# A change to a kernel

A Trainium2 kernel in raw Bass. Each change is traced through the code before it is run; then its result is given, and at the end why.

## The kernel

This version passes the check below. Parts that the changes do not touch are left out, as marked.

~~~python
import concourse.bass as bass
from concourse import mybir
from contextlib import ExitStack
def flamingo_gated_block(nc, x, cT, pack1, wqkv, pack2, w1t, w1s, out):
    fp32, fp32r, u32 = mybir.dt.float32, mybir.dt.float32r, mybir.dt.uint32
    ALU, ACT, AX = mybir.AluOpType, mybir.ActivationFunctionType, mybir.AxisListType
    P, T, D = x.shape
    NH = 16
    HD = D // NH
    NG = 4
    HG = NH // NG
    GP = P // NG
# ... lines 13 to 15 left out
    LN_EPS, TOP_EPS = 1e-5, 1e-9
    T0 = 2
    RB = 4
    NP = T // 2
# ... lines 20 to 22 left out
    with es:
        def sb(name, shape, dt=fp32):
            return es.enter_context(nc.sbuf_tensor(name, shape, dt))
        def sem(name):
            return es.enter_context(nc.semaphore(name))
        xs = sb("xs", [P, T, D])
# ... lines 29 to 31 left out
        wproj = sb("wproj", [D, 3 * D])
        w1 = sb("w1", [D, NE, H2])
        w1l = sb("w1l", [D, NE, H2])
        ident = pk1[:, 0:128]
        head_mask = pk1[:, 128:132]
        row_mask = pk1[:, 132:136]
        bqc, bkc, bvc = pk1[:, 136:137], pk1[:, 137:138], pk1[:, 138:139]
        gates = pk1[:, 139:141]
        wout = pk2[:, 0:128]
        wo_in = pk2[:, 128:384]
        boutb = pk2[:, 384:512]
        bob = pk2[:, 512:640]
        wg_in = pk2[:, 640:648]
        wg_last = pk2[:, 648:656]
        iota8 = pk2[:, 656:664]
        ones_r = sb("ones_r", [P, P], fp32r)
        idle = sb("idle", [P, 512], mybir.dt.bfloat16)
        half_pow = sb("half_pow", [P, T])
        tanh_g = sb("tanh_g", [P, 2])
        wqs = sb("wqs", [D, D])
        bqs = sb("bqs", [D, 1])
        bvl = sb("bvl", [D, P])
        wout_t = sb("wout_t", [D, D])
        woT = sb("woT", [P, 2, D])
        wgT = sb("wgT", [D, NE])
        bob_t = sb("bob_t", [P, D])
        bout_t = sb("bout_t", [P, D])
        stats = sb("stats", [P, T, 6])
# ... lines 60 to 65 stand in the diff
        qk_lo = sb("qk_lo", [D, 2, 2, 2 * P], fp32r)
        q_hi_m = sb("q_hi_m", [D, 2, HG, P], fp32r)
# ... lines 68 to 77 left out
        x1 = sb("x1", [P, T, D])
        stats2 = sb("stats2", [P, 2, 6])
# ... lines 80 to 85 stand in the diff
        x_lo = sb("x_lo", [D, T, P], fp32r)
        lg = sb("lg", [P, T, NE])
# ... lines 88 to 103 left out
        w_hi = sb("w_hi", [D, NE, H2], fp32r)
# ... lines 105 to 113 left out
        ps = es.enter_context(nc.psum_tensor("ps", [P, 8, 512], fp32))
        MXB, SCB, PVB, QKB, AB, VEB = 0, 2, 4, 5, 6, 7
# ... lines 116 to 118 left out
        out_stored = [sem(f"out_stored{n}") for n in range(2)]
        pack1_loaded = sem("pack1_loaded")
# ... lines 121 to 127 stand in the diff
        pe_scores = sem("pe_scores")
        pe_values = sem("pe_values")
# ... lines 130 to 133 left out
        pe_xn2_turned = sem("pe_xn2_turned")
        pe_logits = sem("pe_logits")
        pe_hidden = sem("pe_hidden")
# ... lines 137 to 143 stand in the diff
        act_values = sem("act_values")
        act_attended = sem("act_attended")
        act_xn2 = sem("act_xn2")
        act_logits = sem("act_logits")
        act_router_exp = sem("act_router_exp")
        act_w1_high = sem("act_w1_high")
# ... lines 150 to 153 left out
        dve_v_zeroed = sem("dve_v_zeroed")
        dve_variances = sem("dve_variances")
# ... lines 156 to 162 stand in the diff
        dve_qk_low = sem("dve_qk_low")
        dve_maxima = sem("dve_maxima")
        dve_max_masked = sem("dve_max_masked")
# ... lines 166 to 172 stand in the diff
        dve_part_sums = sem("dve_part_sums")
        dve_gated_sums = sem("dve_gated_sums")
        dve_result = sem("dve_result")
        pool_constants = sem("pool_constants")
        pool_v_ones = sem("pool_v_ones")
# ... lines 178 to 184 stand in the diff
        pool_bias_residual = sem("pool_bias_residual")
        pool_residual = sem("pool_residual")
        block = es.enter_context(nc.Block())
        def bc(ap, n):
            return ap.unsqueeze(2).to_broadcast([ap.shape[0], ap.shape[1], n])
        def rep(ap, n):
# ... lines 191 to 196 stand in the diff
            flat = v_pad[:, :, :].rearrange("p b c -> p (b c)")
# ... lines 198 to 204 stand in the diff
        ROUTE = {EARLY: (2,), EARLY + 1: (3,), EARLY + 2: (4, 5), EARLY + 3: (6,), EARLY + 4: (7,), EARLY + 5: (8,),
                 EARLY + 6: (9, 10), EARLY + 7: (11,)}
        ROUTE_STAGES = 12
        steps = range(-3, T + 3)
        @block.sync
# ... lines 210 to 216 stand in the diff
                sp.dma_start(w1[:, 2 * n:2 * n + 2, :], w1t[:, 2 * n:2 * n + 2, :]).then_inc(w1_loaded[n], 16)
                sp.dma_start(w1l[:, 2 * n:2 * n + 2, :], w1s[:, 2 * n:2 * n + 2, :]).then_inc(w1_loaded[n], 16)
            for t in range(T):
                sp.wait_ge(dve_result, t + 1)
                sp.dma_start(out[t], y[:, t % 2, :]).then_inc(out_stored[t % 2], 16)
            for n in range(2):
                sp.wait_ge(out_stored[n], 16 * (T // 2))
        @block.gpsimd
        def _(pool):
            nc.gpsimd.memset(half_pow[:, :], -0.5).then_inc(pool_constants, 1)
            nc.gpsimd.memset(neg_max[:, :, :], 0.0).then_inc(pool_constants, 1)
            nc.gpsimd.memset(xn2[:, :, D - 1:D], 1.0).then_inc(pool_constants, 1)
            pool.wait_ge(pool_constants, 1)
            def inverse_deviation(n):
# ... lines 231 to 240 stand in the diff
                    pool.wait_ge(pack1_loaded, 16)
                pool.wait_ge(act_qk_high, 2 * p + 1)
                if t >= 2:
                    pool.wait_ge(pe_max_scores, 2 * (t - 1))
                nc.gpsimd.tensor_tensor(k_hi_m[:, t % 2], rep(qk_hi[:, p % 2, 1, c:c + P].bitcast(fp32), HG),
                                        bc(head_mask, P), ALU.mult).then_inc(pool_k_masked, 1)
            def queries_masked(t):
# ... lines 248 to 250 left out
                pool.wait_ge(act_qk_high, 2 * p + 2)
                nc.gpsimd.tensor_tensor(q_hi_m[:, t % 2], rep(qk_hi[:, p % 2, 0, c:c + P].bitcast(fp32), HG),
                                        bc(head_mask, P), ALU.mult).then_inc(pool_q_masked, 1)
                pool.wait_ge(dve_qk_low, 2 * p + 1)
                nc.gpsimd.tensor_tensor(q_lo_m[:, t % 2], rep(qk_lo[:, p % 2, 0, c:c + P].bitcast(fp32), HG),
                                        bc(head_mask, P), ALU.mult).then_inc(pool_q_masked, 1)
            def w1_centred(e):
                pool.wait_ge(w1_loaded[e // 2], 32)
                nc.gpsimd.tensor_tensor(w1[:, e, :], w1[:, e, :], w1l[:, e, :],
                                        ALU.subtract).then_inc(pool_w1_centred, 1)
            def w1_low(e):
                pool.wait_ge(act_w1_high, e + 1)
                nc.gpsimd.tensor_tensor(w_lo[:, e, :], w1[:, e, :], w_hi[:, e, :].bitcast(fp32),
                                        ALU.subtract).then_inc(pool_w1_low, 1)
            def expert_added(t, e):
# ... lines 266 to 268 left out
                nc.gpsimd.tensor_tensor(gacc[:, t % 2, :], gacc[:, t % 2, :], gl[:, e - 1, :],
                                        ALU.add).then_inc(pool_experts_added, 1)
# ... lines 271 to 276 stand in the diff
                                        ALU.mult).then_inc(pool_bias_residual, 1)
                pool.wait_ge(pool_bias_residual, 2 * b + 1)
                nc.gpsimd.tensor_tensor(x1[:, t:t + RB, :], x1[:, t:t + RB, :], bo_share[:, :, :],
                                        ALU.add).then_inc(pool_bias_residual, 1)
# ... lines 281 to 302 stand in the diff
                        expert_added(0, e)
            for t in range(T):
                if t == RB:
                    bias_residual(1)
                for e in range(4 if t == 0 else 1, NE - 2 if t < T - 1 else LAST_ADDED + 1):
# ... lines 308 to 313 stand in the diff
                act.wait_ge(pe_scores, 2 * t + half + 1)
                if t >= 2:
                    act.wait_ge(pe_values, 2 * (t - 2) + half + 1)
                nc.scalar.activation(probs[:, t % 2, 2 * half:2 * half + 2, :], ps[:, SCB:SCB + 2, :],
                                     ACT.Exp).then_inc(act_probs, 1)
            def logits_out(t):
                act.wait_ge(pe_logits, t + 1)
                nc.scalar.copy(lg[:, t, :], ps[:, AB, 0:NE]).then_inc(act_logits, 1)
            def router_exp(b):
                act.wait_ge(dve_routed, ROUTE_STAGES * b + 2)
# ... lines 324 to 338 stand in the diff
                    act.wait_ge(dve_v_zeroed, 1)
                if p >= 2:
                    act.wait_ge(pe_values, 4 * (p - 1))
                nc.scalar.copy(v_heads(4 * (p % 2), 4)[:, :, :, 0:HD],
                               ps[:, AB, 0:2 * P].rearrange("p (b k c) -> p b k c", b=4,
                                                            c=HD)).then_inc(act_v, 1)
            def sigmoid(n):
                if n >= 3:
                    act.wait_ge(dve_gated, 2 * (n - 2))
                for k, e in enumerate(((0, 2),) if n < LAST else ((0, 1), (1, 2))):
                    act.wait_ge(pe_hidden, n + 1 + k)
                    b = 2 * (n % 3)
                    nc.scalar.activation(sig[:, n % 3, e[0]:e[1], :], ps[:, b + e[0]:b + e[1], HH:H2],
                                         ACT.Sigmoid).then_inc(act_sigmoids, 1)
            def hidden_out(t):
# ... lines 354 to 356 left out
                nc.scalar.copy(gT[:, t % 2, :, :], ps[:, 6, 0:2 * P]).then_inc(act_gated, 1)
# ... lines 358 to 397 stand in the diff
                    if t >= 2:
                        act.wait_ge(pe_attention_out, t - 1)
                    nc.scalar.copy(attT[:, t % 2, :], ps[:, AB, 0:P]).then_inc(act_attended, 1)
                if on(i - 2):
                    t = i - 2
# ... lines 403 to 409 stand in the diff
                    sigmoid(0)
                if i == T:
                    sigmoid(3)
                if i == T + 1:
                    sigmoid(5)
                if i == T + 2:
                    sigmoid(6)
            for n in range(EARLY, T * PAIRS):
                sigmoid(n)
# ... lines 419 to 424 left out
        def _(dve):
# ... lines 426 to 430 left out
            def statistics(n):
                tiles = range(GROUPS[n], GROUPS[n + 1])
                dve.wait_ge(x_loaded[n > 0], 16)
                for t in tiles:
                    last = nc.vector.bn_stats(stats[:, t, :], xs[:, t, :])
                link(last)
                for t in tiles:
                    last = nc.vector.bn_aggr(mv[:, t, :], stats[:, t, :])
                link(last)
# ... lines 440 to 449 stand in the diff
                dve.wait_ge(act_qk_high, 2 * (p + 1))
# ... lines 451 to 457 stand in the diff
                dve.wait_ge(pe_max_scores, 2 * t + half + 1)
                if half == 0 and t >= 2:
                    dve.wait_ge(pe_maxima_turned, t - 1)
                if half == 0 and t == 0:
                    dve.wait_ge(pool_constants, 3)
                nm = neg_max[:, t % 2, :].rearrange("p (g c) -> p g c", g=NG)
                nc.vector.tensor_reduce(nm[:, 2 * half:2 * half + 2, 0:HG],
                                        ps[:, MXB:MXB + 2, :].rearrange("p g (r j) -> p g r j", r=HG),
                                        AX.X, ALU.max, negate=True).then_inc(dve_maxima, 1)
            def route(b, stages):
                t0 = RB * b
                L = lg[:, t0:t0 + RB, :]
                for k in stages:
                    if k > 0:
                        dve.wait_ge(dve_routed, ROUTE_STAGES * b + k)
                    if k == 0:
                        dve.wait_ge(act_logits, t0 + RB)
                        last = nc.vector.tensor_reduce(lmax[:, :], L, AX.X, ALU.max)
                    elif k == 1:
                        last = nc.vector.tensor_tensor(lsub[:, :, :], L, bc(lmax[:, :], NE), ALU.subtract)
                    elif k == 2:
                        dve.wait_ge(act_router_exp, b + 1)
                        if b:
                            link(nc.vector.tensor_scalar(lsub[:, :, :], pe8[:, :, :], -1.0, 1.0, ALU.mult, ALU.add))
                            link(nc.vector.reciprocal(lsub[:, :, :], lsub[:, :, :]))
                            link(nc.vector.tensor_tensor(pe8[:, :, :], pe8[:, :, :], lsub[:, :, :], ALU.mult))
                        last = nc.vector.tensor_reduce(psum8[:, :], pe8[:, :, :], AX.X, ALU.add)
                    elif k == 3:
                        last = nc.vector.reciprocal(prec8[:, :], psum8[:, :])
                    elif k == 4:
                        last = nc.vector.tensor_tensor(pr8[:, :, :], pe8[:, :, :], bc(prec8[:, :], NE), ALU.mult)
                    elif k == 5:
                        for n in range(RB):
                            last = nc.vector.max(top8[:, n, :], pr8[:, n, :])
                    elif k == 6:
                        for n in range(RB):
                            nc.vector.max_index(idx8[:, n, :], top8[:, n, :], pr8[:, n, :])
                        last = nc.vector.tensor_tensor(s2[:, :], top8[:, :, 0], top8[:, :, 1], ALU.add)
                    elif k == 7:
                        nc.vector.tensor_copy(idxf[:, :, :], idx8[:, :, 0:2])
                        last = nc.vector.tensor_scalar(s2[:, :], s2[:, :], TOP_EPS, None, ALU.add)
                    elif k == 8:
                        for n in range(2):
                            nc.vector.tensor_tensor(eq8[:, n, :, :], rep(iota8, RB), bc(idxf[:, :, n], NE),
                                                    ALU.is_equal)
                        last = nc.vector.reciprocal(r2[:, :], s2[:, :])
                    elif k == 9:
                        last = nc.vector.tensor_tensor(w2[:, :, :], top8[:, :, 0:2], bc(r2[:, :], 2), ALU.mult)
                    elif k == 10:
                        nc.vector.tensor_tensor(scomb[:, t0:t0 + RB], w2[:, :, 0], w2[:, :, 1], ALU.add)
                        for n in range(2):
                            last = nc.vector.tensor_tensor(eq8[:, n, :, :], eq8[:, n, :, :], bc(w2[:, :, n], NE),
                                                           ALU.mult)
                    else:
                        last = nc.vector.tensor_tensor(comb[:, t0:t0 + RB, :], eq8[:, 0, :, :], eq8[:, 1, :, :],
                                                       ALU.add)
                    last.then_inc(dve_routed, 1)
            def gated(n):
# ... lines 516 to 518 left out
                for e in (2 * (n % PAIRS), 2 * (n % PAIRS) + 1):
# ... lines 520 to 531 left out
                    nc.vector.scalar_tensor_tensor(dst, ps[:, 2 * (n % 3) + e % 2, 0:HH], comb[:, t, e:e + 1],
                                                   sig[:, n % 3, e % 2, :], ALU.mult,
                                                   ALU.mult).then_inc(dve_gated, 1)
                    if n == LAST and e == NE - 2:
                        dve.wait_ge(pool_experts_added, (NE - 3) * t + LAST_ADDED)
                        dve.wait_ge(dve_part_sums, T)
                        nc.vector.tensor_tensor(gb[:, :], gb[:, :], gacc[:, t % 2, :],
                                                ALU.add).then_inc(dve_part_sums, 1)
                if n == LAST - 1 or (n < LAST and n % PAIRS == PAIRS - 1):
                    dve.wait_ge(dve_gated, 2 * (n + 1))
                    nc.vector.tensor_tensor(gb[:, :], gl[:, e - 2, :], gl[:, e - 1, :],
                                            ALU.add).then_inc(dve_part_sums, 1)
            def experts_sum(t):
                if t >= 2:
                    dve.wait_ge(pe_gated_turned, t - 1)
                if t < T - 1:
                    dve.wait_ge(dve_part_sums, t + 1)
                    dve.wait_ge(pool_experts_added, (NE - 3) * (t + 1))
                    nc.vector.tensor_tensor(gsum[:, t % 2, :], gb[:, :], gacc[:, t % 2, :],
                                            ALU.add).then_inc(dve_gated_sums, 1)
                else:
                    dve.wait_ge(dve_part_sums, T + 1)
                    link(nc.vector.tensor_tensor(gb[:, :], gb[:, :], gl[:, NE - 3, :], ALU.add))
                    dve.wait_ge(dve_gated, NE * T)
                    nc.vector.tensor_tensor(gsum[:, t % 2, :], gb[:, :], gl[:, NE - 2, :],
                                            ALU.add).then_inc(dve_gated_sums, 1)
            def result(t):
# ... lines 559 to 563 left out
                nc.vector.tensor_tensor(y[:, t % 2, :], ps[:, 7, 0:D], x1[:, t, :], ALU.add).then_inc(dve_result, 1)
# ... lines 565 to 594 stand in the diff
                    if t == 0:
                        dve.wait_ge(pool_residual, 1)
                    nc.vector.tensor_tensor(x1[:, t, :], ps[:, VEB, 0:D], x1[:, t, :], ALU.add).then_inc(dve_x1, 1)
                    dve.wait_ge(dve_x1, t + 1)
                    link(nc.vector.bn_stats(stats2[:, t % 2, :], x1[:, t, :]))
# ... lines 600 to 607 stand in the diff
                    route(0, range(2, 8))
                if i == 0:
# ... lines 610 to 615 stand in the diff
                    o = ps[:, VEB, 0:2 * P].rearrange("p (k c) -> p k c", c=GP)[:, :, 0:2 * (HD + 1)].rearrange(
# ... lines 617 to 621 left out
                    nc.vector.tensor_tensor(att[:, t % 2, :].rearrange("p (k h c) -> p k h c", h=2, c=HD),
                                            o[:, :, :, 0:HD],
                                            rd.unsqueeze(3).to_broadcast([P, NH // 2, 2, HD]),
                                            ALU.mult).then_inc(dve_attended, 1)
                if on(i + 1):
# ... lines 627 to 630 left out
                    nc.vector.tensor_tensor(max_m[:, t % 2, :, :], rep(ps[:, VEB, 0:P], HG), bc(row_mask, P),
# ... lines 632 to 640 stand in the diff
                if i == T:
# ... lines 642 to 661 stand in the diff
                    gated(0)
# ... lines 663 to 671 left out
            for n in range(EARLY, T * PAIRS):
# ... lines 673 to 679 left out
                elif n % PAIRS == PAIRS - 1 and EARLY < n < LAST:
# ... lines 681 to 684 left out
        @block.tensor
# ... lines 686 to 705 stand in the diff
                last.then_inc(pe_v_projected, 1)
            def max_scores(t, half):
                n = 2 * t + half
                p, c = t // 2, P * (t % 2)
                if half == 0:
                    pe.wait_ge(act_qk_high, 2 * (p + 1))
                    pe.wait_ge(pool_k_masked, t + 1)
                if n >= 1:
                    pe.wait_ge(dve_maxima, n)
                for g in (2 * half, 2 * half + 1):
                    r = slice(GP * g, GP * (g + 1))
                    last = mm(ps[:, MXB + g % 2, :], qk_hi[r, p % 2, 0, c:c + P], k_hi_m[r, t % 2, :, :], start=True,
                              stop=True)
                last.then_inc(pe_max_scores, 1)
            def scores(t, half):
# ... lines 721 to 724 left out
                if half == 0:
                    pe.wait_ge(pool_q_masked, 2 * (t + 1))
                    pe.wait_ge(dve_qk_low, 2 * (p + 1))
                    if t == 0:
                        pe.wait_ge(dve_ones, 1)
                gs = [(ps[:, SCB + g % 2, :], slice(GP * g, GP * (g + 1))) for g in (2 * half, 2 * half + 1)]
                for o, r in gs:
                    mm(o, qk_hi[r, p % 2, 1, c:c + P], q_hi_m[r, t % 2, :, :], start=True, stop=False)
                for o, r in gs:
                    mm(o, qk_hi[r, p % 2, 1, c:c + P], q_lo_m[r, t % 2, :, :], start=False, stop=False)
                for o, r in gs:
                    mm(o, qk_lo[r, p % 2, 1, c:c + P], q_hi_m[r, t % 2, :, :], start=False, stop=False)
                if half == 0:
                    pe.wait_ge(dve_max_masked, t + 1)
                for o, r in gs:
                    last = mm(o, ones_r[r, :], max_m[r, t % 2, :, :], start=False, stop=True)
                last.then_inc(pe_scores, 1)
            def weighted(t, half):
                pe.wait_ge(act_probs, 2 * t + half + 1)
                if half == 0:
                    pe.wait_ge(act_v, t // 2 + 1)
# ... lines 746 to 749 left out
                for gp in range(2):
                    for r in range(HG):
                        last = mm(ps[GP * r:GP * (r + 1), PVB, P * gp:P * (gp + 1)], v_slot(t, half, HG * gp + r),
                                  probs[:, t % 2, 2 * half + gp, P * r:P * (r + 1)], start=(half == 0 and gp == 0),
# ... lines 754 to 762 stand in the diff
                if j == 0:
                    pe.wait_ge(dve_x_low, t + 1)
# ... lines 765 to 774 left out
                for e in (2 * j, 2 * j + 1):
                    o = ps[:, 2 * (n % 3) + e % 2, :]
                    mm(o, x_hi[:, t, :], w_hi[:, e, :], start=True, stop=False)
                    mm(o, x_hi[:, t, :], w_lo[:, e, :], start=False, stop=False)
                    last = mm(o, x_lo[:, t, :], w_hi[:, e, :], start=False, stop=True)
                    if n == LAST and e % 2 == 0:
                        last.then_inc(pe_hidden, 1)
# ... lines 782 to 787 stand in the diff
                    last = mm(ps[:, 7, 0:D], gT[:, t % 2, k, :], woT[:, k, :], start=(k == 0), stop=(k == 1))
                last.then_inc(pe_ffn_out, 1)
            def turn(t):
                pe.wait_ge(dve_gated_sums, t + 1)
                if t == 0:
                    pe.wait_ge(act_logits, T)
                else:
                    pe.wait_ge(act_gated, t)
# ... lines 796 to 817 stand in the diff
                    if on(i):
                        pe.wait_ge(dve_max_masked, i + 1)
                    mm(ps[:, VEB, 0:D], attT[:, t % 2, :], wout_t[:, :], start=True,
                       stop=True).then_inc(pe_attention_out, 1)
                if on(i - 1):
# ... lines 823 to 842 stand in the diff
                    t = i - 1
# ... lines 844 to 848 left out
                    for k in range(2):
                        last = nc.tensor.transpose(ps[:, VEB, P * k:P * (k + 1)],
                                                   o_sb[:, t % 2, P * k:P * (k + 1)], ident)
                    last.then_inc(pe_values_turned, 1)
                if on(i):
                    weighted(i, 0)
                if on(i + 1):
                    t = i + 1
                    pe.wait_ge(dve_maxima, 2 * (t + 1))
                    if t == 1:
                        pe.wait_ge(dve_bout_scaled, 1)
# ... lines 860 to 879 stand in the diff
                if i == T:
                    experts(3)
                if on(i - 2):
                    t = i - 2
                    if on(i - 1):
# ... lines 885 to 891 stand in the diff
                if i == T + 1:
# ... lines 893 to 903 left out
def kernel(**inputs):
# ... lines 905 to 909 left out
    T, P, D = x.shape
# ... lines 911 to 933 left out
    w1t = W1.transpose(2, 0, 1).copy()
    w1t[127] = b1
    w1s = np.broadcast_to(W1[:, :, 127][None], (D, NE, H2)).copy()
# ... lines 937 to 953 left out
~~~

## The check

Each version is built for the chip and then run in the instruction-level simulator with its race detector on. The run must end, and the outputs must be finite and agree with the reference within bounds. A version can fail by a data race, a semaphore race, a deadlock, NaN or inf, wrong values, a read of memory that it has not written, or a refusal by the build. The simulator fills memory that was never written with NaN and refuses most reads of bytes that still belong to an earlier tile.

## Change 1, to the kernel above

~~~diff
--- before.py
+++ after.py
@@ -60,6 +60,7 @@
         mv = sb("mv", [P, T, 2])
         var_eps = sb("var_eps", [P, T])
         rstd = sb("rstd", [P, T])
+        shift = sb("shift", [P, T])
         xn = sb("xn", [P, 4, D])
         xT = sb("xT", [D, 2, 2 * P])
         qk_hi = sb("qk_hi", [D, 2, 2, 2 * P], fp32r)
@@ -80,6 +81,7 @@
         mv2 = sb("mv2", [P, 2, 2])
         var2 = sb("var2", [P, 2])
         rstd2 = sb("rstd2", [P, 2])
+        shift2 = sb("shift2", [P, 2])
         xn2 = sb("xn2", [P, 2, D])
         xn2T = sb("xn2T", [D, 2, P])
         x_hi = sb("x_hi", [D, T, P], fp32r)
@@ -121,7 +123,8 @@
         pack2_loaded = sem("pack2_loaded")
         wqkv_loaded = sem("wqkv_loaded")
         pe_xn_turned = sem("pe_xn_turned")
-        pe_projected = sem("pe_projected")
+        pe_keys = sem("pe_keys")
+        pe_queries = sem("pe_queries")
         pe_v_projected = sem("pe_v_projected")
         pe_max_scores = sem("pe_max_scores")
         pe_maxima_turned = sem("pe_maxima_turned")
@@ -137,7 +140,11 @@
         pe_gated_turned = sem("pe_gated_turned")
         pe_ffn_out = sem("pe_ffn_out")
         act_tanh = sem("act_tanh")
+        act_xn = sem("act_xn")
         act_xT = sem("act_xT")
+        act_normed2 = sem("act_normed2")
+        act_out_weights = sem("act_out_weights")
+        act_ffn_weights = sem("act_ffn_weights")
         act_qk_high = sem("act_qk_high")
         act_v = sem("act_v")
         act_probs = sem("act_probs")
@@ -156,7 +163,7 @@
         dve_wq_scaled = sem("dve_wq_scaled")
         dve_bq_scaled = sem("dve_bq_scaled")
         dve_ones = sem("dve_ones")
-        dve_out_weights = sem("dve_out_weights")
+        dve_v_bias = sem("dve_v_bias")
         dve_bout_scaled = sem("dve_bout_scaled")
         dve_ffn_weights = sem("dve_ffn_weights")
         dve_xn = sem("dve_xn")
@@ -166,7 +173,6 @@
         dve_attended = sem("dve_attended")
         dve_x1 = sem("dve_x1")
         dve_variance2 = sem("dve_variance2")
-        dve_xn2 = sem("dve_xn2")
         dve_x_low = sem("dve_x_low")
         dve_routed = sem("dve_routed")
         dve_gated = sem("dve_gated")
@@ -178,7 +184,9 @@
         pool_rstd = sem("pool_rstd")
         pool_k_masked = sem("pool_k_masked")
         pool_q_masked = sem("pool_q_masked")
+        pool_shift = sem("pool_shift")
         pool_rstd2 = sem("pool_rstd2")
+        pool_shift2 = sem("pool_shift2")
         pool_w1_centred = sem("pool_w1_centred")
         pool_w1_low = sem("pool_w1_low")
         pool_experts_added = sem("pool_experts_added")
@@ -191,6 +199,10 @@
             return ap.unsqueeze(1).to_broadcast([ap.shape[0], n, ap.shape[1]])
         def on(t):
             return 0 <= t < T
+        def queries_bank(p):
+            return SCB + 1 if p == 0 else QKB
+        def xn_bank(p):
+            return PVB if p == 0 else QKB
         def v_heads(b, n):
             return v_pad[:, b:b + n, 0:256].rearrange("p b (k c) -> p b k c", c=GP)
         def v_slot(t, half, k):
@@ -198,7 +210,8 @@
             at = (t % 4) * 2 * VB + 256 * half + GP * k
             return flat[:, at:at + GP]
         GROUPS = (0, T0, 2 * T0, T)
-        FILL = (16, 4, 8, 4)
+        FILL = (12, 4, 8, 6)
+        REST = 3
         LAST = T * PAIRS - 1
         LAST_ADDED = 3
         EARLY = 7
@@ -210,7 +223,6 @@
         def _(sp):
             sp.dma_start(xs[:, 0:T0], x[:, 0:T0]).then_inc(x_loaded[0], 16)
             sp.dma_start(pk1[:, :], pack1).then_inc(pack1_loaded, 16)
-            sp.dma_start(wproj[:, :], wqkv).then_inc(wqkv_loaded, 16)
             sp.dma_start(xs[:, T0:T], x[:, T0:T]).then_inc(x_loaded[1], 16)
             sp.dma_start(pk2[:, :], pack2).then_inc(pack2_loaded, 16)
             for n in range(PAIRS):
@@ -231,10 +243,14 @@
                 g = slice(GROUPS[n], GROUPS[n + 1])
                 pool.wait_ge(dve_variances, n + 1)
                 nc.gpsimd.tensor_tensor(rstd[:, g], var_eps[:, g], half_pow[:, g], ALU.pow).then_inc(pool_rstd, 1)
+                if n:
+                    pool.wait_ge(pool_rstd, n + 1)
+                    nc.gpsimd.tensor_tensor(shift[:, g], mv[:, g, 0], rstd[:, g], ALU.mult).then_inc(pool_shift, 1)
+                    pool.wait_ge(pool_shift, 2 * n - 1)
+                    nc.gpsimd.tensor_scalar(shift[:, g], shift[:, g], -1.0, None, ALU.mult).then_inc(pool_shift, 1)
             inverse_deviation(0)
             pool.wait_ge(dve_v_zeroed, 1)
             nc.gpsimd.memset(v_heads(0, 8)[:, :, :, HD:HD + 1], 1.0).then_inc(pool_v_ones, 1)
-            inverse_deviation(1)
             def keys_masked(t):
                 p, c = t // 2, P * (t % 2)
                 if t == 0:
@@ -271,6 +287,8 @@
             def bias_residual(b):
                 t = RB * b
                 pool.wait_ge(dve_routed, ROUTE_STAGES * (b + 1))
+                if b == 0:
+                    pool.wait_ge(act_ffn_weights, 2)
                 if b:
                     pool.wait_ge(pool_bias_residual, 2 * b)
                 nc.gpsimd.tensor_tensor(bo_share[:, :, :], rep(bob_t[:, :], RB), bc(scomb[:, t:t + RB], D),
@@ -281,22 +299,29 @@
             for i in steps:
                 if on(i + 1):
                     queries_masked(i + 1)
-                if i == 0:
-                    pool.wait_ge(dve_bout_scaled, 1)
-                    nc.gpsimd.tensor_tensor(x1[:, :, :], xs[:, :, :], rep(bout_t[:, :], T),
-                                            ALU.add).then_inc(pool_residual, 1)
+                if on(i):
+                    w1_centred(i)
+                if on(i + 2):
+                    keys_masked(i + 2)
+                if i == -2:
+                    inverse_deviation(1)
+                if i == -1:
+                    inverse_deviation(2)
                 if on(i - 2):
                     t = i - 2
                     pool.wait_ge(dve_variance2, t + 1)
                     nc.gpsimd.tensor_tensor(rstd2[:, t % 2:t % 2 + 1], var2[:, t % 2:t % 2 + 1],
                                             half_pow[:, 0:1], ALU.pow).then_inc(pool_rstd2, 1)
-                if on(i + 2):
-                    keys_masked(i + 2)
-                if i == -2:
-                    inverse_deviation(2)
+                    pool.wait_ge(pool_rstd2, t + 1)
+                    nc.gpsimd.tensor_scalar(shift2[:, t % 2:t % 2 + 1], mv2[:, t % 2, 0:1],
+                                            rstd2[:, t % 2:t % 2 + 1], -1.0, ALU.mult,
+                                            ALU.mult).then_inc(pool_shift2, 1)
                 if on(i):
-                    w1_centred(i)
                     w1_low(i)
+                if i == 0:
+                    pool.wait_ge(dve_bout_scaled, 1)
+                    nc.gpsimd.tensor_tensor(x1[:, :, :], xs[:, :, :], rep(bout_t[:, :], T),
+                                            ALU.add).then_inc(pool_residual, 1)
                 if i == T:
                     bias_residual(0)
                     for e in range(1, 4):
@@ -308,6 +333,7 @@
                     expert_added(t, e)
         @block.scalar
         def _(act):
+            act.dma_start(wproj[:, :], wqkv).then_inc(wqkv_loaded, 16)
             act.dma_start(cts[:, 0:T0], cT[:, 0:T0]).then_inc(ctx_loaded[0], 16)
             act.dma_start(cts[:, T0:T], cT[:, T0:T]).then_inc(ctx_loaded[1], 16)
             def exp(t, half):
@@ -324,15 +350,27 @@
                 nc.scalar.activation(pe8[:, :, :], lsub[:, :, :],
                                      ACT.Sigmoid if b else ACT.Exp).then_inc(act_router_exp, 1)
             def high_parts(p):
-                act.wait_ge(pe_projected, p + 1)
                 if p == 0:
+                    act.wait_ge(pe_keys, 1)
                     act.wait_ge(pack1_loaded, 16)
-                    act.wait_ge(dve_bq_scaled, 1)
+                else:
+                    act.wait_ge(pe_queries, p + 1)
                 if p >= 2:
                     act.wait_ge(pe_scores, 4 * (p - 1))
-                for k in (1, 0):
-                    nc.scalar.activation(qk_hi[:, p % 2, k, :], ps[:, QKB, 2 * k * P:2 * (k + 1) * P], ACT.Identity,
-                                         bias=(bqs[:, :], bkc)[k]).then_inc(act_qk_high, 1)
+                nc.scalar.activation(qk_hi[:, p % 2, 1, :], ps[:, QKB, 2 * P:4 * P], ACT.Identity,
+                                     bias=bkc).then_inc(act_qk_high, 1)
+                if p == 0:
+                    act.wait_ge(pe_queries, 1)
+                    act.wait_ge(dve_bq_scaled, 1)
+                nc.scalar.activation(qk_hi[:, p % 2, 0, :], ps[:, queries_bank(p), 0:2 * P], ACT.Identity,
+                                     bias=bqs[:, :]).then_inc(act_qk_high, 1)
+            def normalized(t):
+                if t in GROUPS:
+                    act.wait_ge(pool_shift, 2 * GROUPS.index(t))
+                if t >= 4:
+                    act.wait_ge(pe_xn_turned, t // 2 - 1)
+                nc.scalar.activation(xn[:, t % 4, :], xs[:, t, :], ACT.Identity, bias=shift[:, t:t + 1],
+                                     scale=rstd[:, t:t + 1]).then_inc(act_xn, 1)
             def values_in(p):
                 act.wait_ge(pe_v_projected, p + 1)
                 if p == 0:
@@ -358,40 +396,62 @@
             for i in steps:
                 if on(i):
                     exp(i, 0)
+                if i % 2 == 0 and on(i + 2):
+                    high_parts((i + 2) // 2)
+                    values_in((i + 2) // 2)
+                if i % 2 == 1 and on(i + 3):
+                    p = (i + 3) // 2
+                    act.wait_ge(pe_xn_turned, p + 1)
+                    if p >= 2:
+                        act.wait_ge(pe_queries, p - 1)
+                    nc.scalar.copy(xT[:, p % 2, :], ps[:, xn_bank(p), 0:2 * P]).then_inc(act_xT, 1)
                 if on(i - 1):
                     t = i - 1
                     act.wait_ge(pe_values, 2 * (t + 1))
                     if t >= 2:
                         act.wait_ge(pe_values_turned, t - 1)
                     nc.scalar.copy(o_sb[:, t % 2, :], ps[:, PVB, 0:2 * P]).then_inc(act_values, 1)
+                if i == T:
+                    sigmoid(1)
                 if on(i - 3):
                     logits_out(i - 3)
-                if i == T:
-                    sigmoid(1)
-                if i % 2 == 0 and on(i + 2):
-                    high_parts((i + 2) // 2)
-                    values_in((i + 2) // 2)
                 if i == -2:
+                    normalized(2)
+                    normalized(3)
                     nc.scalar.activation(tanh_g[:, :], gates, ACT.Tanh).then_inc(act_tanh, 1)
+                if i == -1:
+                    act.wait_ge(pack2_loaded, 16)
+                    act.wait_ge(act_tanh, 1)
+                    nc.scalar.activation(wout_t[:, :], wout, ACT.Copy,
+                                         scale=tanh_g[:, 0:1]).then_inc(act_out_weights, 1)
+                    nc.scalar.activation(woT[:, :, :].rearrange("p k d -> p (k d)"), wo_in, ACT.Copy,
+                                         scale=tanh_g[:, 1:2]).then_inc(act_ffn_weights, 1)
+                    nc.scalar.activation(bob_t[:, :], bob, ACT.Copy,
+                                         scale=tanh_g[:, 1:2]).then_inc(act_ffn_weights, 1)
+                if i >= 0 and on(i + 4):
+                    normalized(i + 4)
                 if on(i):
+                    act.wait_ge(pool_w1_centred, i + 1)
+                    nc.scalar.copy(w_hi[:, i, :], w1[:, i, :]).then_inc(act_w1_high, 1)
                     exp(i, 1)
                 if i == T - 2:
                     router_exp(0)
                 if i == T - 1:
                     nc.scalar.activation(table[:, :], tanh_g[:, 0:1], ACT.Sigmoid)
-                if on(i):
-                    act.wait_ge(pool_w1_centred, i + 1)
-                    nc.scalar.copy(w_hi[:, i, :], w1[:, i, :]).then_inc(act_w1_high, 1)
                 if i == T:
                     sigmoid(2)
                 if i == T + 1:
                     sigmoid(4)
-                if i % 2 == 1 and on(i + 3):
-                    p = (i + 3) // 2
-                    act.wait_ge(pe_xn_turned, p + 1)
-                    if p >= 2:
-                        act.wait_ge(pe_projected, p - 1)
-                    nc.scalar.copy(xT[:, p % 2, :], ps[:, QKB, 0:2 * P]).then_inc(act_xT, 1)
+                if on(i - 2):
+                    t = i - 2
+                    act.wait_ge(pool_shift2, t + 1)
+                    if t == 0:
+                        act.wait_ge(pool_constants, 3)
+                    if t >= 2:
+                        act.wait_ge(pe_xn2_turned, t - 1)
+                    nc.scalar.activation(xn2[:, t % 2, 0:D - 1], x1[:, t, 0:D - 1], ACT.Identity,
+                                         bias=shift2[:, t % 2:t % 2 + 1],
+                                         scale=rstd2[:, t % 2:t % 2 + 1]).then_inc(act_normed2, 1)
                 if on(i - 1):
                     t = i - 1
                     act.wait_ge(pe_attended_turned, t + 1)
@@ -403,7 +463,6 @@
                     act.wait_ge(pe_xn2_turned, t + 1)
                     if t >= 2:
                         act.wait_ge(pe_logits, t - 1)
-                        act.wait_ge(dve_x_low, t - 1)
                     nc.scalar.copy(xn2T[:, t % 2, :], ps[:, AB, 0:P]).then_inc(act_xn2, 1)
                     nc.scalar.copy(x_hi[:, t, :], ps[:, AB, 0:P]).then_inc(act_xn2, 1)
                 if i == T - 1:
@@ -440,10 +499,8 @@
                 nc.vector.tensor_scalar(var_eps[:, tiles[0]:tiles[-1] + 1], mv[:, tiles[0]:tiles[-1] + 1, 1],
                                         LN_EPS, None, ALU.add).then_inc(dve_variances, 1)
             def normalized(t):
-                if t in GROUPS:
-                    dve.wait_ge(pool_rstd, 1 + GROUPS.index(t))
-                if t >= 4:
-                    dve.wait_ge(pe_xn_turned, t // 2 - 1)
+                if t == 0:
+                    dve.wait_ge(pool_rstd, 1)
                 nc.vector.tensor_scalar(xn[:, t % 4, :], xs[:, t, :], mv[:, t, 0:1], rstd[:, t:t + 1],
                                         ALU.subtract, ALU.mult).then_inc(dve_xn, 1)
             def low_parts(p):
@@ -451,7 +508,8 @@
                 if p >= 2:
                     dve.wait_ge(pe_scores, 4 * (p - 1))
                 for k in range(2):
-                    nc.vector.scalar_tensor_tensor(qk_lo[:, p % 2, k, :], ps[:, QKB, 2 * k * P:2 * (k + 1) * P],
+                    nc.vector.scalar_tensor_tensor(qk_lo[:, p % 2, k, :],
+                                                   ps[:, (queries_bank(p), QKB)[k], 2 * k * P:2 * (k + 1) * P],
                                                    (bqs[:, :], bkc)[k], qk_hi[:, p % 2, k, :].bitcast(fp32),
                                                    ALU.add, ALU.subtract).then_inc(dve_qk_low, 1)
             def maxima(t, half):
@@ -565,30 +623,25 @@
             nc.vector.memset(idle[:, :], 0.0).then_inc(dve_idle_zeroed, 1)
             nc.vector.memset(v_pad[:, :, :], 0.0).then_inc(dve_v_zeroed, 1)
             statistics(0)
+            normalized(0)
+            normalized(1)
             dve.wait_ge(wqkv_loaded, 16)
             nc.vector.tensor_scalar(wqs[:, :], wproj[:, 0:D], SCALE, None, ALU.mult).then_inc(dve_wq_scaled, 1)
-            normalized(0)
-            normalized(1)
             dve.wait_ge(pack1_loaded, 16)
             nc.vector.tensor_scalar(bqs[:, :], bqc, SCALE, None, ALU.mult).then_inc(dve_bq_scaled, 1)
+            statistics(1)
             nc.vector.tensor_scalar(ones_r[:, :], ident, 0.0, 1.0, ALU.mult, ALU.add).then_inc(dve_ones, 1)
+            dve.wait_ge(dve_ones, 1)
+            nc.vector.tensor_scalar(bvl[:, :], ones_r[:, :].bitcast(fp32), bvc, None, ALU.mult).then_inc(dve_v_bias, 1)
             dve.wait_ge(dve_bq_scaled, 1)
             for i in steps:
+                if on(i - 3):
+                    t = i - 3
+                    dve.wait_ge(act_xn2, 2 * (t + 1))
+                    nc.vector.tensor_tensor(x_lo[:, t, :], ps[:, AB, 0:P], x_hi[:, t, :].bitcast(fp32),
+                                            ALU.subtract).then_inc(dve_x_low, 1)
                 if on(i + 1):
                     maxima(i + 1, 0)
-                if i == 0:
-                    dve.wait_ge(pack2_loaded, 16)
-                    dve.wait_ge(act_tanh, 1)
-                    nc.vector.tensor_scalar(wout_t[:, :], wout, tanh_g[:, 0:1], None,
-                                            ALU.mult).then_inc(dve_out_weights, 1)
-                    nc.vector.tensor_scalar(bvl[:, :], ones_r[:, :].bitcast(fp32), bvc, None,
-                                            ALU.mult).then_inc(dve_out_weights, 1)
-                if i == 1:
-                    nc.vector.tensor_scalar(woT[:, :, :].rearrange("p k d -> p (k d)"), wo_in, tanh_g[:, 1:2], None,
-                                            ALU.mult).then_inc(dve_ffn_weights, 1)
-                    nc.vector.tensor_scalar(bob_t[:, :], bob, tanh_g[:, 1:2], None,
-                                            ALU.mult).then_inc(dve_ffn_weights, 1)
-                    nc.vector.tensor_tensor(wgT[:, :], wg_in, wg_last, ALU.subtract).then_inc(dve_ffn_weights, 1)
                 if on(i - 2):
                     t = i - 2
                     dve.wait_ge(pe_attention_out, t + 1)
@@ -600,8 +653,6 @@
                     link(nc.vector.bn_aggr(mv2[:, t % 2, :], stats2[:, t % 2, :]))
                     nc.vector.tensor_scalar(var2[:, t % 2:t % 2 + 1], mv2[:, t % 2, 1:2], LN_EPS, None,
                                             ALU.add).then_inc(dve_variance2, 1)
-                if i == -2:
-                    statistics(1)
                 if on(i + 1):
                     maxima(i + 1, 1)
                 if i == T - 1:
@@ -610,6 +661,7 @@
                     dve.wait_ge(pe_value_bias, 1)
                     nc.vector.scalar_tensor_tensor(bout_t[:, :], boutb, tanh_g[:, 0:1], ps[:, VEB, 0:D], ALU.mult,
                                                    ALU.add).then_inc(dve_bout_scaled, 1)
+                    nc.vector.tensor_tensor(wgT[:, :], wg_in, wg_last, ALU.subtract).then_inc(dve_ffn_weights, 1)
                 if on(i - 1):
                     t = i - 1
                     dve.wait_ge(pe_values_turned, t + 1)
@@ -632,9 +684,7 @@
                                             ALU.mult).then_inc(dve_max_masked, 1)
                 if i % 2 == 0 and on(i + 2):
                     low_parts((i + 2) // 2)
-                if i == -2:
-                    normalized(2)
-                    normalized(3)
+                if i == -1:
                     statistics(2)
                 if i == T - 1:
                     route(0, range(8, ROUTE_STAGES))
@@ -642,20 +692,6 @@
                     gated(1)
                 if i == T + 1:
                     gated(4)
-                if on(i - 2):
-                    t = i - 2
-                    dve.wait_ge(pool_rstd2, t + 1)
-                    if t >= 2:
-                        dve.wait_ge(pe_xn2_turned, t - 1)
-                    nc.vector.tensor_scalar(xn2[:, t % 2, 0:D - 1], x1[:, t, 0:D - 1], mv2[:, t % 2, 0:1],
-                                            rstd2[:, t % 2:t % 2 + 1], ALU.subtract, ALU.mult).then_inc(dve_xn2, 1)
-                if on(i + 4) and i >= 0:
-                    normalized(i + 4)
-                if on(i - 3):
-                    t = i - 3
-                    dve.wait_ge(act_xn2, 2 * (t + 1))
-                    nc.vector.tensor_tensor(x_lo[:, t, :], xn2T[:, t % 2, :], x_hi[:, t, :].bitcast(fp32),
-                                            ALU.subtract).then_inc(dve_x_low, 1)
                 if i == T - 2:
                     route(0, range(0, 2))
                 if i == T - 1:
@@ -686,20 +722,23 @@
         def _(pe):
             mm = nc.tensor.matmul
             def project(p):
-                pe.wait_ge(act_xT, p + 1)
                 if p < 2:
                     pe.wait_ge(ctx_loaded[p], 16)
+                if p >= 1:
+                    pe.wait_ge(act_xT, p + 1)
                 c0 = cts[:, 2 * p:2 * p + 2, :].rearrange("d t p -> d (t p)")
-                mm(ps[:, QKB, 2 * P:4 * P], wproj[:, D:2 * D], c0, start=True, stop=True)
+                mm(ps[:, QKB, 2 * P:4 * P], wproj[:, D:2 * D], c0, start=True, stop=True).then_inc(pe_keys, 1)
                 if p == 0:
                     pe.wait_ge(dve_wq_scaled, 1)
-                mm(ps[:, QKB, 0:2 * P], wqs[:, :], xT[:, p % 2, :], start=True, stop=True).then_inc(pe_projected, 1)
-                if p >= 3:
-                    pe.wait_ge(act_logits, 2 * p - 4)
+                    pe.wait_ge(act_xT, p + 1)
+                mm(ps[:, queries_bank(p), 0:2 * P], wqs[:, :], xT[:, p % 2, :], start=True,
+                   stop=True).then_inc(pe_queries, 1)
+                if p == 1:
+                    pe.wait_ge(act_v, 1)
                 elif p == 2:
                     pe.wait_ge(act_attended, 1)
-                elif p == 1:
-                    pe.wait_ge(act_v, 1)
+                elif p >= 3:
+                    pe.wait_ge(dve_x_low, 2 * p - 4)
                 for n in range(2):
                     last = mm(ps[:, AB, n * P:(n + 1) * P], cts[:, 2 * p + n, :], wproj[:, 2 * D:3 * D], start=True,
                               stop=True)
@@ -754,9 +793,10 @@
                                   stop=(half == 1 and gp == 1))
                 last.then_inc(pe_values, 1)
             def logits(t):
-                pe.wait_ge(act_xn2, 2 * (t + 1))
+                pe.wait_ge(dve_x_low, t + 1)
+                pe.wait_ge(act_v, min((t + 3) // 2 + 2, NP))
                 if t == 0:
-                    pe.wait_ge(dve_ffn_weights, 3)
+                    pe.wait_ge(dve_ffn_weights, 1)
                 mm(ps[:, AB, 0:NE], xn2T[:, t % 2, :], wgT[:, :], start=True, stop=True).then_inc(pe_logits, 1)
             def experts(n):
                 t, j = n // PAIRS, n % PAIRS
@@ -782,6 +822,8 @@
                 last.then_inc(pe_hidden, 1)
             def down(t):
                 pe.wait_ge(act_gated, t + 1)
+                if t == 0:
+                    pe.wait_ge(act_ffn_weights, 2)
                 if t >= 1:
                     pe.wait_ge(dve_result, t)
                 for k in range(2):
@@ -796,22 +838,35 @@
                 for k in range(2):
                     last = nc.tensor.transpose(ps[:, 6, P * k:P * (k + 1)], gsum[:, t % 2, P * k:P * (k + 1)], ident)
                 last.then_inc(pe_gated_turned, 1)
-            def keep_busy(n):
+            def keep_busy(n, bank):
                 for _ in range(n):
-                    mm(ps[:, VEB, :], idle[:, 0:P], idle[:, :], start=True, stop=True)
+                    mm(ps[:, bank, :], idle[:, 0:P], idle[:, :], start=True, stop=True)
             pe.wait_ge(dve_idle_zeroed, 1)
-            keep_busy(FILL[0])
+            keep_busy(FILL[0], VEB)
             pe.wait_ge(pack1_loaded, 16)
             pe.wait_ge(wqkv_loaded, 16)
             for i in steps:
                 if on(i + 1):
                     max_scores(i + 1, 0)
                 if i == -1:
-                    keep_busy(FILL[2])
+                    keep_busy(FILL[2], VEB)
                 if i == T:
                     experts(1)
                 if on(i):
                     scores(i, 0)
+                if i % 2 == 0 and on(i + 2):
+                    project((i + 2) // 2)
+                if i % 2 == 1 and on(i + 3):
+                    p = (i + 3) // 2
+                    if p == 0:
+                        pe.wait_ge(dve_xn, 2)
+                    else:
+                        pe.wait_ge(act_xn, 2 * p)
+                        pe.wait_ge(dve_qk_low, 2 * p)
+                    for n in range(2):
+                        last = nc.tensor.transpose(ps[:, xn_bank(p), n * P:(n + 1) * P], xn[:, (2 * p + n) % 4, :],
+                                                   ident)
+                    last.then_inc(pe_xn_turned, 1)
                 if on(i - 2):
                     t = i - 2
                     pe.wait_ge(act_attended, t + 1)
@@ -823,20 +878,19 @@
                     weighted(i - 1, 1)
                 if on(i - 3):
                     logits(i - 3)
-                if on(i + 1):
-                    max_scores(i + 1, 1)
-                if i == -1:
-                    keep_busy(FILL[3])
                 if i == T:
                     experts(2)
                 if i == T + 1:
                     experts(4)
-                if i % 2 == 0 and on(i + 2):
-                    project((i + 2) // 2)
+                if on(i + 1):
+                    max_scores(i + 1, 1)
+                if i == -1:
+                    keep_busy(FILL[3], VEB)
                 if on(i):
                     scores(i, 1)
                 if i == 0:
-                    pe.wait_ge(dve_out_weights, 2)
+                    pe.wait_ge(act_out_weights, 1)
+                    pe.wait_ge(dve_v_bias, 1)
                     pe.wait_ge(dve_max_masked, 1)
                     mm(ps[:, VEB, 0:D], bvl[:, :], wout_t[:, :], start=True, stop=True).then_inc(pe_value_bias, 1)
                 if on(i - 1):
@@ -860,20 +914,10 @@
                     elif t >= 2:
                         pe.wait_ge(dve_attended, t - 1)
                     nc.tensor.transpose(ps[:, VEB, 0:P], neg_max[:, t % 2, :], ident).then_inc(pe_maxima_turned, 1)
-                if i % 2 == 1 and on(i + 3):
-                    p = (i + 3) // 2
-                    pe.wait_ge(dve_xn, 2 * p + 2)
-                    if p >= 1:
-                        pe.wait_ge(dve_qk_low, 2 * p)
-                    for n in range(2):
-                        last = nc.tensor.transpose(ps[:, QKB, n * P:(n + 1) * P], xn[:, (2 * p + n) % 4, :], ident)
-                    last.then_inc(pe_xn_turned, 1)
-                    if p == 0:
-                        keep_busy(FILL[1])
                 if on(i - 1):
                     t = i - 1
                     pe.wait_ge(dve_attended, t + 1)
-                    pe.wait_ge(act_v, min(i // 2 + 2, NP) if i >= 0 else 1)
+                    pe.wait_ge(act_v, min(i // 2 + 2, NP))
                     if t >= 2:
                         pe.wait_ge(act_logits, t - 1)
                     nc.tensor.transpose(ps[:, AB, 0:P], att[:, t % 2, :], ident).then_inc(pe_attended_turned, 1)
@@ -885,7 +929,9 @@
                         pe.wait_ge(act_attended, i)
                     else:
                         pe.wait_ge(act_logits, t)
-                    pe.wait_ge(dve_xn2, t + 1)
+                    if on(i):
+                        keep_busy(REST, AB)
+                    pe.wait_ge(act_normed2, t + 1)
                     nc.tensor.transpose(ps[:, AB, 0:P], xn2[:, t % 2, :], ident).then_inc(pe_xn2_turned, 1)
                 if i == T - 1:
                     experts(0)
~~~

### Trace

1. Hunks in order.
 - New SBUF tiles `shift` and `shift2`.
 - `pe_projected` is split into `pe_keys` and `pe_queries`. `act_xn`, `act_normed2`, `act_out_weights`, `act_ffn_weights`, `dve_v_bias`, `pool_shift` and `pool_shift2` are added; `dve_xn2` and `dve_out_weights` are removed.
 - `queries_bank` (3 for p=0, else 5) and `xn_bank` (4 for p=0, else 5); FILL and REST change.
 - The `wproj` load moves from the SP queue to ACT.
 - Pool: shifts for groups 1 and 2, a new step order, `shift2`, the residual moved later.
 - ACT: `high_parts` split, `normalized(t)` for tiles 2 to 7, weight scalings, xn2 normalization, the xT copy moved up in the step.
 - DVE: loses those jobs; `x_lo` now reads bank AB.
 - PE: `project`, `logits`, `down` and `keep_busy` altered; the xn transposes moved up in the step; `keep_busy(REST, AB)` added.

2. Pool shift counts. GROUPS is (0,2,4,T), and RB=4 with route blocks 0 and 1 gives T=8, NP=4. For n=1, `pool_rstd` is awaited at 2, the first product brings `pool_shift` to 1, `pool.wait_ge(pool_shift, 2 * n - 1)` waits 1, and the negation brings 2. For n=2 the values are 3 and 4. ACT waits `2 * GROUPS.index(t)`: 2 for tile 2, 4 for tile 4. The counts match, and `mv` is covered by `dve_variances`.

3. Banks for p=0. The xn transposes go to bank 4, keys to bank 5, queries to bank 3. Could `scores(0,0)` overwrite bank 3 before it is read? Its `pe.wait_ge(dve_qk_low, 2 * (p + 1))` waits 2, after the DVE's `low_parts(0)`, which itself waits on both ACT reads. Bank 4 is next written by `weighted(0,0)`, which waits on `act_probs`, issued on ACT after a later `act_v` wait chain; the xT copy is earlier still, and the query projection waited on `act_xT`. Nothing open here.

4. Banks for p=1. The transposes into bank 5 wait `dve_qk_low` at 2, so the readers of the first keys have finished. `project(1)` waits `act_xT` at 2 before writing keys beside the turned xn. That is ordered.

5. Bank AB with the new `x_lo` read. The DVE waits `act_xn2` at 2(t+1), so both ACT copies are complete, and the next PE writers wait: `logits(t)` on `dve_x_low` t+1, and `project(3)` at i=4 on `dve_x_low` 2, when turned tiles are 0 and 1. `keep_busy(REST, AB)` follows `pe.wait_ge(act_attended, i)`, so the bank's last reader is done. At i=4, `logits(1)` waits `act_v` at min(4,4)=4, so the V copy is complete. No collision is found.

6. xn2 path. Could the DVE overwrite `mv2` for t+2 while Pool computes `shift2` for t? The DVE waits `pe_attention_out` t+3, issued by PE in step t+4; PE's step t+2 already waited `act_normed2` t+1, which follows `pool_shift2` t+1. This chain also protects `var2`, `rstd2` and `shift2`.

7. Operands. The new Pool operations use SBUF only, as the Trainium skill's GPSIMD page requires. The ACT scale and bias operands are [P,1] columns, as "ScalarE: Activation LUTs" allows. `x_lo` has one PSUM input. All legal.

8. Start-up order, i=-3 to -1. At i=-3 PE waits `dve_xn` 2, the DVE's two preamble tiles, and turns p=0; ACT copies to xT. At i=-2 ACT runs `high_parts(0)` (`act_qk_high` 1, 2), `values_in(0)`, then `normalized(2)` and `normalized(3)`. Pool at i=-2 does `keys_masked(0)`, which needs `act_qk_high` 1, then `inverse_deviation(1)`; the DVE's `statistics(1)` is in its preamble. So `act_xn` reaches 2. At i=-1 PE's p=(−1+3)//2=1 waits `act_xn` 2, satisfied. ACT's xT copy for p=1 then proceeds, as do the weight scalings. `i >= 0` is false, so no tile is normalized.

9. Step i=0. PE: `max_scores(1,0)`, `scores(0,0)`, `project(1)`. ACT: `exp(0,0)`, `high_parts(1)`, `values_in(1)`, then `normalized(4)`, since i+4=4. It waits `pool_shift` 4 (Pool step -1, fed by the DVE's `statistics(2)` at its step -1) and `pe_xn_turned` 4//2-1=1. `act_xn` becomes 3. Then `act_w1_high` needs `pool_w1_centred` 1, and Pool issues that before `keys_masked(2)`. The step completes.

10. Step i=1. Is tile 5 ready when PE needs it? PE has p=(1+3)//2=2 and executes `pe.wait_ge(act_xn, 2 * p)`, i.e. 4. Only ACT's `normalized` increments `act_xn`: tiles 2, 3 and 4 so far, value 3. The fourth increment is `normalized(5)`, called in ACT's step i=1 by `if i >= 0 and on(i + 4)`.

11. Where does ACT stand in that step? Its order is `exp(1,0)`, then `if i % 2 == 1 and on(i + 3)` with `act.wait_ge(pe_xn_turned, p + 1)`, i.e. 3, then the o_sb copy, and only later `normalized(i + 4)`. `pe_xn_turned` is 2 after p=0 and p=1; the third increment is attached to the transposes standing behind PE's wait of step 10. So ACT waits for PE's p=2 transposes, and PE waits for ACT's `normalized(5)`, which sits behind ACT's own wait.

12. Could some other instruction break the cycle? Before the change, the xT copy and the transposes stood near the end of the step and the DVE normalized tile i+4 by itself, so the DVE could reach tile 5. Now both waits are on ACT and PE. The Trainium skill's architecture page gives each engine its own instruction stream, and "PSUM" calls ScalarE's queue strict FIFO, so ACT cannot pass its wait. TensorE's reorder moves only weight loads and cannot produce ACT's increment. The ACT loop between `for i in steps:` and the `act_normed2` lines stands wholly in the diff, directly after `hidden_out`, and holds no other call of `normalized`. The cycle closes on every schedule.

13. Remaining places, briefly. `down` and `bias_residual(0)` wait `act_ffn_weights` 2, and ACT increments it twice. `logits(0)` waits `dve_ffn_weights` 1, incremented once. The value bias waits `act_out_weights` 1 and `dve_v_bias` 1. None of these fails earlier.

14. Weighing. No earlier race, unwritten read or illegal operand was found through i=0. At i=1 ACT stands at `pe_xn_turned` >= 3 with value 2, and PE at `act_xn` >= 4 with value 3. This circular wait does not depend on timing. The forecast is a deadlock.

Verdict before the run: it deadlocks (chance of passing: 3 in 100).

### Result

The version deadlocked.

~~~text
DeadlockException: Deadlock detected!
simulate(): machine quiescent with 9 timeline(s) still parked — deadlock:
  Core 0: PE waits for ACT, ACT waits for PE.
  Core 0: PE is stuck at I-1395 (EventSemaphore, just before kernel.py:867): act_xn (Sem131) is 3 and must be >= 4. ACT I-396 (Activation, kernel.py:372) would add 1, but comes 3 instructions after I-391, where ACT is stuck; 2 more instructions would add to it.
  Core 0: ACT is stuck at I-391 (EventSemaphore, just before kernel.py:407): pe_xn_turned (Sem113) is 2 and must be >= 3. PE I-1397 (Matmult, kernel.py:867) would add 1, but comes 2 instructions after I-1395, where PE is stuck; 1 more instruction would add to it.
  Core 0: DVE is stuck at I-772 (TensorReduce, kernel.py:522): pe_max_scores (Sem117) is 5 and must be >= 6. PE I-1409 (Matmult, kernel.py:756) would add 1, but comes 12 instructions after I-1395, where PE is stuck; 10 more instructions would add to it.
  Core 0: SP is stuck at I-65 (DMACopy, kernel.py:233): dve_result (Sem169) is 0 and must be >= 1. DVE I-1051 (TensorTensor, kernel.py:622) would add 1, but comes 163 instructions after I-772, where DVE is stuck; 7 more instructions would add to it.
  Core 0: PL is stuck at I-137 (TensorTensor, kernel.py:279): act_w1_high (Sem144) is 1 and must be >= 2. ACT I-398 (TensorCopy, kernel.py:435) would add 1, but comes 4 instructi
~~~

## Trying a fix

Steps 10 and 11 found it: PE's `act_xn` at 3 of 4 lacks `normalized(5)`, while ACT's `pe_xn_turned` at 2 of 3 is the p=2 wait in front of that call. This repair puts the normalization before the xT wait, which also serves p=3.

~~~diff
--- before.py
+++ after.py
@@ -400,4 +400,6 @@
                     high_parts((i + 2) // 2)
                     values_in((i + 2) // 2)
+                if i >= 0 and on(i + 4):
+                    normalized(i + 4)
                 if i % 2 == 1 and on(i + 3):
                     p = (i + 3) // 2
@@ -429,6 +431,4 @@
                     nc.scalar.activation(bob_t[:, :], bob, ACT.Copy,
                                          scale=tanh_g[:, 1:2]).then_inc(act_ffn_weights, 1)
-                if i >= 0 and on(i + 4):
-                    normalized(i + 4)
                 if on(i):
                     act.wait_ge(pool_w1_centred, i + 1)
~~~

At i=1 tile 5 brings `act_xn` to 4 before ACT waits for p=2; at i=3 tile 7 brings it to 6. The moved call waits only for `pool_shift` 4 from Pool's step -1 and for turns 1 or 2, all issued earlier. No count or space changes. The remaining risk is a later race, mainly in bank AB, that the deadlock hid. Chance of passing: 82 in 100.

The patched version passed the check.

The pass confirms that tile 5 ahead of the p=2 wait, and tile 7 ahead of the p=3 wait, opens the circle; the patched version was not run on a chip. The patch cures the order and adds no wait. It keeps the change, but at even steps, where no xT copy waits, the normalization also moves ahead of the `o_sb` copy.

## Why change 1 failed

The deciding rule is in the code: each wait precedes the other's increment in its own queue. By the Trainium skill's "PSUM", ScalarE's queue is strict FIFO, and by its TensorE page only weight loads are pulled ahead. A chip would hang as well; not run there.

In the first kernel the DVE ran `normalized(i + 4)`, and its queue did not stand behind the xT copy, so tile 5 could be made while ACT waited.

The trace in hindsight. The forecast of a deadlock was right, and steps 10 and 11 decided it. Step 12 goes too far where it says that the ACT loop "holds no other call of `normalized`": `normalized(2)` and `normalized(3)` stand there at i=-2, but step 10 had already counted both. Step 2 took T=8 from the use of RB=4, since the shapes are left out. The message agrees: after the missing increment, 2 more would add to `act_xn` (tiles 6 and 7) and 1 more to `pe_xn_turned` (p=3). Its stuck DVE wait on `pe_max_scores` and the stuck Pool wait on `act_w1_high` also bear out step 9's claim that step i=0 completes. The bank reasoning of step 5 concerns steps that the failing run never reached; the patched version leaves those lines as they are and passes.

To carry over. When work moves to another engine's queue, or a wait moves within a queue, check for each loop trip whether an increment that the producer of that queue's wait needs, directly or through other engines, now stands behind the wait.
